# A change to a kernel

A Trainium2 kernel in Tile for eight cores. Each change is traced through the code before it is run; then its result is given, and at the end why.

## The inputs

From the reference program:

~~~python
kernel_name = 'mk_flamingo_gated_d2_seqx_r8_9332f6'
~~~

The reference program's inputs, by name, type and shape, before any split over the cores:

~~~text
x: bfloat16 [16, 128, 128]
ctx_512: bfloat16 [16, 77, 64]
g_xattn: bfloat16 [2]
g_ffn: bfloat16 [2]
L0_xattn_Wq: bfloat16 [128, 128]
L0_xattn_Wkv: bfloat16 [256, 64]
L0_xattn_Wo: bfloat16 [128, 128]
L0_ffn_gate_w: bfloat16 [128, 8]
L0_ffn_w1: bfloat16 [8, 128, 512]
L0_ffn_w2: bfloat16 [8, 512, 128]
L1_xattn_Wq: bfloat16 [128, 128]
L1_xattn_bq: bfloat16 [128]
L1_xattn_Wk: bfloat16 [64, 128]
L1_xattn_bk: bfloat16 [128]
L1_xattn_Wv: bfloat16 [64, 128]
L1_xattn_bv: bfloat16 [128]
L1_xattn_Wo: bfloat16 [128, 128]
L1_xattn_bo: bfloat16 [128]
L1_ffn_Wr: bfloat16 [8, 128]
L1_ffn_br: bfloat16 [8]
L1_ffn_W1: bfloat16 [8, 512, 128]
L1_ffn_b1: bfloat16 [8, 512]
L1_ffn_W2: bfloat16 [8, 128, 512]
L1_ffn_b2: bfloat16 [8, 128]
L1_ffn_gamma: bfloat16 [128]
L1_ffn_beta: bfloat16 [128]
~~~

## The kernel

This version passes the check below. Parts that the changes do not touch are left out, as marked.

~~~python
import random
from concourse import mybir
import concourse.bass as bass
F = mybir.dt.float32
B = mybir.dt.bfloat16
AF = mybir.ActivationFunctionType
OP = mybir.AluOpType
AX = mybir.AxisListType
ET = mybir.EngineType
MESH = ("core_a", "core_b", "hbm")
GROUPS = [list(range(8))]
BANKS = 7
CAPS = {"a": 6, "h": 4, "y": 2, "m": 3}
LAT = {"PE": 0.2, "DVE": 0.16, "ACT": 0.13, "POOL": 0.2, "LOAD": 0.0, "NET": 0.0}
WARM, COLD = 5.0, 1.6
ROUNDS = 3000
BACK = 6.0
SHIFT = 0.25
def input_shard_spec():
    return {
        "x": (MESH, None, None),
        "ctx_512": (MESH, None, None),
        "L1_ffn_W1": (MESH, None, None),
        "L1_ffn_W2": (MESH, None, None),
        "L1_ffn_b1": (MESH, None),
    }
class Bank:
    def __init__(self, plan, shape, dt, cls):
        self.plan, self.shape, self.dt, self.cls = plan, shape, dt, cls
        self.users, self.index, self.tile = [], None, None
    def __getitem__(self, k):
        if self.tile is None:
            self.plan.bank_n += 1
            self.tile = self.plan.psum.tile(self.shape, self.dt, name="k%d" % self.plan.bank_n,
                                            offset=2048 * self.index)
        return self.tile[k]
class Op:
    def __init__(self, eng, dur, fn, r, w, at, lead):
        self.eng, self.dur, self.fn, self.r, self.w, self.at, self.lead = eng, dur, fn, r, w, at, lead
        self.deps, self.succ, self.prio, self.end = set(), [], 0.0, None
        self.alts, self.tiled, self.shift = [(eng, dur, fn)], False, 0.0
        self.hold = 0.0
class Plan:
    def __init__(self, psum):
        self.psum, self.ops, self.bank_n = psum, [], 0
        self.lead, self.filler = 0.0, None
        self.last_w, self.readers = {}, {}
    def bank(self, shape, dt=F, cls="m"):
        return Bank(self, shape, dt, cls)
    def op(self, eng, dur, fn, r=(), w=(), at=0.0):
        o = Op(eng, dur, fn, r, w, at, self.lead)
        for k in r:
            if k in self.last_w:
                o.deps.add(self.last_w[k])
            self.readers.setdefault(k, []).append(o)
        for k in w:
            if k in self.last_w:
                o.deps.add(self.last_w[k])
            o.deps.update(self.readers.get(k, ()))
            self.last_w[k] = o
            self.readers[k] = []
        o.deps.discard(o)
        for k in list(r) + list(w):
            if isinstance(k, Bank) and o not in k.users:
                k.users.append(o)
        self.ops.append(o)
        return o
    def either(self, alts, r=(), w=(), at=0.0):
        o = self.op(*alts[0], r=r, w=w, at=at)
        o.alts = list(alts)
        return o
    def schedule(self, lead):
        for o in self.ops:
            o.end, o.wait, o.ready = None, len(o.deps), max(o.at, o.hold)
            o.rank = o.prio + lead * o.lead + o.shift
            for k in o.banks:
                k.index = None
        free, order, kind = {}, [], None
        banks = [[0.0, None, 0] for _ in range(BANKS)]
        todo = [o for o in self.ops if not o.wait]
        while todo:
            ready = []
            for o in todo:
                base, new = o.ready, o.fresh
                if new:
                    cls = new[0].cls
                    used = sum(1 for s in banks if s[1] is not None and s[1].cls == cls)
                    slots = sorted(s[0] for s in banks if s[1] is None)
                    if used + len(new) > CAPS[cls] or len(slots) < len(new):
                        continue
                    base = max(base, slots[len(new) - 1])
                best = None
                for eng, dur, fn in o.alts:
                    t = max([base, free.get(eng, 0.0)] + [d.end + (LAT[d.eng] if d.eng != eng or eng != "PE" else 0.0)
                                                          for d in o.deps])
                    if best is None or t + dur < best[0] + best[2] - 1e-9:
                        best = (t, eng, dur, fn)
                ready.append((best[0], o, best))
            if not ready:
                return None
            t0 = min(x[0] for x in ready) + 0.05
            t, o, (_, o.eng, o.dur, o.fn) = max((x for x in ready if x[0] <= t0), key=lambda x: x[1].rank)
            if o.fresh:
                slots = sorted((i for i in range(BANKS) if banks[i][1] is None), key=lambda i: banks[i][0])
                for k, i in zip(o.fresh, slots):
                    k.index = i
                    banks[i][1:] = k, len(k.users)
            dur = o.dur
            if o.eng == "PE":
                dur *= COLD if t < WARM else 1.0
                if o.tiled != kind:
                    dur += 0.1
                kind = o.tiled
            o.start, o.end = t, t + dur
            free[o.eng] = o.end
            todo.remove(o)
            order.append(o)
            for n in o.succ:
                n.wait -= 1
                if not n.wait:
                    todo.append(n)
            for s in banks:
                if s[1] is not None and o in s[1].users:
                    s[2] -= 1
                    if not s[2]:
                        s[0], s[1] = o.end + 0.1, None
        self.order = order
        return max(o.end for o in order) + 0.02 * sum(o.end for o in self.marks)
    def blockers(self):
        before, last = {}, {}
        for o in self.order:
            before[o] = last.get(o.eng)
            last[o.eng] = o
        pairs, o = [], max(self.ops, key=lambda o: o.end)
        while o is not None:
            dep = max(o.deps, key=lambda d: d.end + (LAT[d.eng] if d.eng != o.eng or o.eng != "PE" else 0.0), default=None)
            at = 0.0 if dep is None else dep.end + (LAT[dep.eng] if dep.eng != o.eng or o.eng != "PE" else 0.0)
            p = before[o]
            if p is not None and p.end > at + 0.02:
                pairs.append((p, o))
            o = dep
        return pairs
    def improve(self, rounds):
        rng = random.Random(1)
        best, lead = None, 0.0
        for n in range(12):
            got = self.schedule(0.5 * n)
            if got is not None and (best is None or got < best):
                best, lead = got, 0.5 * n
        def keep():
            for o in self.ops:
                o.was = o.start
            return self.blockers()
        self.schedule(lead)
        pairs = keep()
        for n in range(rounds):
            some = rng.sample(self.ops, rng.choice((1, 2, 3)))
            pair = rng.choice(pairs) if pairs and n % 3 else None
            if pair:
                some = list(dict.fromkeys(list(pair) + some[1:]))
            old = [(o.shift, o.hold) for o in some]
            if pair and rng.random() < 0.6:
                p, o = pair
                p.hold = o.was + rng.uniform(-0.4, 0.6)
            elif pair:
                pair[0].shift = pair[1].rank - pair[0].rank + pair[0].shift - rng.uniform(0.1, 2.0)
            for o in some[2:] if pair else some:
                if rng.random() < 0.5:
                    o.shift = rng.gauss(0.0, 2.5)
                elif rng.random() < 0.3:
                    o.hold = 0.0
                else:
                    o.hold = o.was + rng.uniform(0.0, 1.0) ** 2 * 4.0
            got = self.schedule(lead)
            if got is not None and got <= best + 1e-9:
                best = got
                pairs = keep()
            else:
                for o, x in zip(some, old):
                    o.shift, o.hold = x
        self.schedule(lead)
        return best
    def prepare(self):
        for o in self.ops:
            for d in o.deps:
                d.succ.append(o)
        for o in reversed(self.ops):
            o.prio = o.dur + max([s.prio + LAT[o.eng] for s in o.succ], default=0.0)
            o.banks = list(dict.fromkeys(k for k in list(o.r) + list(o.w) if isinstance(k, Bank)))
            o.marks = any(isinstance(k, tuple) and k[0] in ("x", "yo") for k in o.w)
            o.fresh = [k for k in o.banks if k.users[0] is o]
        self.marks = [o for o in self.ops if o.marks]
    def run(self):
        self.prepare()
        self.improve(ROUNDS)
        last = 0.6
        for o in self.order:
            if o.eng == "PE":
                step = 0.053 if o.start < WARM else 0.033
                for _ in range(int((o.start - last) / step + (0.5 if o.start < WARM else -3.0))):
                    self.filler()
                last = o.end
            if o.fn is not None:
                o.fn()
def mm(n, f32=False):
    return n / 1950.0 * (4 if f32 else 1)
def dv(n):
    return (n + 62) / 960.0
def ac(n):
    return (n + 62) / 1200.0
def kernel(tc, ins, outs):
    nc = tc.nc
    V, S, G, T = nc.vector, nc.scalar, nc.gpsimd, nc.tensor
    with tc.sbuf_pool(name="c", bufs=1) as cp, tc.psum_pool(name="pm", bufs=1) as pm, \
            tc.manual_schedule(engines={ET.PE, ET.DVE, ET.Activation, ET.Pool, ET.SP}):
        P = Plan(pm)
        op, bank = P.op, P.bank
        num = [0]
        def ct(shape, dt, name):
            num[0] += 1
            return cp.tile(shape, dt, name="%s_%d" % (name, num[0]))
        queue = [0.0, 0.0]
        def ld(name, shape, src, dur=0.06, t=None):
            if t is None:
                t = ct(shape, B, name)
                dst = t[:]
            else:
                dst = t
            nc.sync.dma_start(out=dst, in_=src)
            queue[1] = max(queue[0] + 1.0, queue[1]) + dur
            queue[0] += 0.38
            op("LOAD", 0.0, None, w=[name], at=queue[1] + 0.95)
            return t
        def row(name, n, p=128):
            return ins[name][:].unsqueeze(0).broadcast_to([p, n])
        S.preload_act_table(AF.Exp)
        xin = ld("xin", [128, 2, 128], ins["x"][:, :, :].rearrange("b p f -> p b f"), 0.36)
        wkv0 = ld("wkv0", [128, 2, 64], ins["L0_xattn_Wkv"][:, :].rearrange("(t p) f -> p t f", t=2), 0.18)
        ctx = ld("ctx", [77, 2, 64], ins["ctx_512"][:, :, :].rearrange("b p f -> p b f"), 0.11)
        wq0 = ld("wq0", [128, 128], ins["L0_xattn_Wq"][:, :], 0.18)
        W1s = ld("W1s", [128, 4, 128], ins["L1_ffn_W1"][0, :, :].rearrange("(p c) d -> p c d", c=4), 0.4)
        b1s = ld("b1s", [128, 4], ins["L1_ffn_b1"][0, :].rearrange("(p c) -> p c", c=4))
        gb = ct([128, 4], B, "gb")
        ld("gb0", None, row("g_xattn", 2), t=gb[:, 0:2])
        ld("gb1", None, row("g_ffn", 2), t=gb[:, 2:4])
        wo0 = ld("wo0", [128, 128], ins["L0_xattn_Wo"][:, :], 0.18)
        W2s = ld("W2s", [128, 512], ins["L1_ffn_W2"][0, :, :], 0.4)
        wk1 = ld("wk1", [64, 128], ins["L1_xattn_Wk"][:, :], 0.09)
        bk1 = ld("bk1", [128, 1], ins["L1_xattn_bk"][:].unsqueeze(1))
        wv1 = ld("wv1", [64, 128], ins["L1_xattn_Wv"][:, :], 0.09)
        bv1 = ld("bv1", [77, 128], row("L1_xattn_bv", 128, 77), 0.11)
        gw0 = ld("gw0", [128, 8], ins["L0_ffn_gate_w"][:, :])
        w1 = ct([128, 8, 512], B, "w1")
        w2 = ct([128, 8, 4, 128], B, "w2")
        w1v = ins["L0_ffn_w1"][:, :, :].rearrange("e d f -> d e f")
        w2v = ins["L0_ffn_w2"][:, :, :].rearrange("e (p c) d -> p e c d", c=4)
        for k in range(2):
            ld("w1%d" % k, None, w1v[:, 4 * k:4 * k + 4], 1.59, t=w1[:, 4 * k:4 * k + 4])
            ld("w2%d" % k, None, w2v[:, 4 * k:4 * k + 4], 1.59, t=w2[:, 4 * k:4 * k + 4])
        wq1 = ld("wq1", [128, 128], ins["L1_xattn_Wq"][:, :], 0.18)
        bq1 = ld("bq1", [128, 1], ins["L1_xattn_bq"][:].unsqueeze(1))
        wo1 = ld("wo1", [128, 128], ins["L1_xattn_Wo"][:, :], 0.18)
        bo1 = ld("bo1", [128, 128], row("L1_xattn_bo", 128), 0.18)
        wr1 = ld("wr1", [8, 128], ins["L1_ffn_Wr"][:, :])
        br1 = ld("br1", [128, 8], row("L1_ffn_br", 8))
        b2 = ld("b2", [8, 128], ins["L1_ffn_b2"][:, :])
        gam = ld("gam", [128, 128], row("L1_ffn_gamma", 128), 0.18)
        bet = ld("bet", [128, 128], row("L1_ffn_beta", 128), 0.18)
        idb = ct([128, 128], B, "idb")
        hone = ct([128, 4], B, "hone")
        idn = ct([128, 128], B, "idn")
        idf = ct([128, 128], F, "idf")
        hm = ct([128, 4, 4], F, "hm")
        hmask = ct([128, 4], F, "hmask")
        mhalf = ct([128, 1], F, "mhalf")
        va = [ct([77, 2, 16, 9], B, "va%d" % l) for l in range(2)]
        sts = ct([128, 10, 9], F, "sts")
        fill = pm.tile([128, 128], F, name="fill", offset=2048 * 7)
        P.filler = lambda: T.matmul(fill[:, 0:64], idb[:], idb[:, 0:64], start=True, stop=True)
        def c_idb():
            G.memset(idb[:], 0.0)
            G.affine_select(idb[:], idb[:], pattern=[[-1, 128]], compare_op=OP.not_equal, fill=1.0, base=0,
                            channel_multiplier=1)
        def c_hm():
            G.memset(hm[:], 8.0 ** -0.5)
            G.affine_select(hm[:], hm[:], pattern=[[-32, 4], [-8, 4]], compare_op=OP.is_ge, fill=0.0, base=0,
                            channel_multiplier=1)
            G.affine_select(hm[:], hm[:], pattern=[[32, 4], [8, 4]], compare_op=OP.is_ge, fill=0.0, base=7,
                            channel_multiplier=-1)
        def c_sts():
            G.memset(sts[:], 0.0)
            G.memset(sts[:, :, 8], 128 * 1e-5)
            G.memset(mhalf[:], -0.5)
# ... lines 294 to 298 left out
        op("POOL", 0.5, lambda: G.tensor_scalar(idn[:], idb[:], -1.0, None, op0=OP.mult), r=["idb"], w=["idn"])
        op("POOL", 0.23, lambda: G.tensor_copy(idf[:], idb[:]), r=["idb"], w=["idf"], at=4.6)
        op("POOL", 0.27, lambda: G.memset(va[1][:], 1.0), w=["va1"], at=4.9)
        op("DVE", 0.09, lambda: V.tensor_reduce(hmask[:], hm[:].rearrange("p i j -> p j i"), axis=AX.X, op=OP.add),
           r=["hm"], w=["hmask"])
        op("POOL", 0.13, lambda: G.tensor_scalar(hone[:], hmask[:], 8.0 ** 0.5, None, op0=OP.mult), r=["hmask"],
           w=["hone"], at=5.0)
# ... lines 306 to 309 left out
        wr1T = ct([128, 8], F, "wr1T")
        def tr(src, n, cols, rid, key, bshape, pieces, dst, view=lambda a: a, at=0.0):
            k = bank(bshape, B)
            op("PE", sum(mm(n) for _ in pieces), lambda: [T.transpose(k[d], s, rid) for s, d in pieces],
               r=(src if isinstance(src, list) else [src]) + ["idb"], w=[k], at=at)
            P.either([("ACT", ac(cols), lambda: S.copy(dst[:], view(k[:]))),
                      ("DVE", dv(cols), lambda: V.tensor_copy(dst[:], view(k[:])))], r=[k], w=[key])
        A_ = slice(None)
# ... lines 318 to 321 left out
        tr("wo0", 128, 128, idb[:], "wo0T", [128, 128], [(wo0[:], A_)], wo0T)
        tr("wr1", 8, 8, idb[:8, :8], "wr1T", [128, 8], [(wr1[:], A_)], wr1T)
        gw0f = ct([128, 8], F, "gw0f")
        op("POOL", 0.13, lambda: G.tensor_copy(gw0f[:], gw0[:]), r=["gw0"], w=["gw0f"])
        tg = ct([128, 4], F, "tg")
        op("ACT", 0.1, lambda: S.activation(tg[:], gb[:], AF.Tanh), r=["gb0", "gb1"], w=["tg"])
        tgh = ct([128, 1], F, "tgh")
        op("POOL", 0.17, lambda: G.tensor_scalar(tgh[:], tg[:, 2:3], 0.5, None, op0=OP.mult), r=["tg"], w=["tgh"])
        bk1f = ct([128, 1], F, "bk1f")
        op("POOL", 0.13, lambda: G.tensor_scalar(bk1f[:], bk1[:], 8.0 ** -0.5, None, op0=OP.mult), r=["bk1"],
           w=["bk1f"])
        bqf = ct([128, 1], F, "bqf")
        op("POOL", 0.13, lambda: G.tensor_copy(bqf[:], bq1[:]), r=["bq1"], w=["bq1f"], at=6.0)
        wo1f = ct([128, 128], F, "wo1f")
        op("POOL", 0.23, lambda: G.tensor_copy(wo1f[:], wo1[:]), r=["wo1"], w=["wo1f"])
        b2f = ct([8, 128], F, "b2f")
        op("POOL", 0.23, lambda: G.tensor_copy(b2f[:], b2[:]), r=["b2"], w=["b2f"])
        tbo, tgam, tbet = [ct([128, 128], F, n) for n in ("tbo", "tgam", "tbet")]
        for n, t, s, c in (("tbo", tbo, bo1, 1), ("tgam", tgam, gam, 3), ("tbet", tbet, bet, 3)):
            op("POOL", 0.57, lambda t=t, s=s, c=c: G.tensor_scalar(t[:], s[:], tg[:, c:c + 1], None, op0=OP.mult),
               r=["tg", {"tbo": "bo1", "tgam": "gam", "tbet": "bet"}[n]], w=[n])
        rsum, soff = ct([128, 4], F, "rsum"), ct([128, 4], F, "soff")
        W1b = ct([128, 4, 128], B, "W1b")
        wsum = ct([128, 4, 64], F, "wsum")
        n, x = 64, W1s[:]
        while n:
            y = wsum[:, :, 0:n] if n > 1 else rsum[:].unsqueeze(2)
            op("POOL", 0.09 + 0.0037 * n, lambda x=x, y=y, n=n: G.tensor_tensor(y, x[:, :, 0:n], x[:, :, n:2 * n], op=OP.add),
               r=["W1s"], w=["rsum"])
            n, x = n // 2, wsum[:]
        op("POOL", 0.13, lambda: G.tensor_scalar(rsum[:], rsum[:], -SHIFT, None, op0=OP.mult), r=["rsum"], w=["rsum"])
        op("POOL", 0.13, lambda: G.tensor_tensor(soff[:], rsum[:], b1s[:], op=OP.add), r=["rsum", "b1s"], w=["soff0"])
        op("POOL", 0.13, lambda: G.tensor_scalar(soff[:], soff[:], 1.0 / (128 * SHIFT), None, op0=OP.mult),
           r=["soff0"], w=["soff"])
        op("POOL", 1.0, lambda: G.tensor_tensor(W1b[:], W1s[:], soff[:].unsqueeze(2).broadcast_to([128, 4, 128]),
                                                op=OP.add), r=["soff", "W1s"], w=["W1b"])
        wmine = ct([128, 8, 128], B, "wmine")
        wall = ct([128, 8, 1024], B, "wall")
        for k in range(2):
            tr("W1b" if k == 0 else "W2s", 128, 512, idb[:], "wmine%d" % k, [128, 4, 128],
               [(W1b[:, c] if k == 0 else W2s[:, c:512:4], (A_, c)) for c in range(4)],
               wmine[:, 4 * k:4 * k + 4], at=BACK)
        yo = [ct([128, 128], B, "yo") for _ in range(2)]
        every = [ct([64, 8, 2, 128], B, "every") for _ in range(2)]
        shared = tc.collective(replica_groups=GROUPS, sems=3, shared_outs=[wall[:], every[0][:], every[1][:]])
        cc = shared.__enter__()
        def gather(k, dst, src, pat, sizes=None):
            cc.remote_dma_broadcast_einops(dst, src, remote_sem=cc.sems[k], repeat=pat, sizes=sizes)
            cc.wait_inc(cc.sems[k], 16, acquire=[dst])
        op("POOL", 0.1, lambda: gather(0, wall[:], wmine[:].rearrange("p c f -> p (c f)"), "R p f -> S p R f"),
           r=["wmine0", "wmine1"], w=["sent"], at=13.0)
        op("NET", 7.0, None, r=["sent"], w=["wall"])
        lnk = [0]
        def ln(xkey, xt):
            k = lnk[0]
            lnk[0] += 1
            mv, rs = ct([128, 2], F, "mv"), ct([128, 1], F, "rs")
            op("DVE", 0.2, lambda: V.bn_stats(sts[:, k, 0:6], xt), r=[xkey, "sts"], w=[("st", k)])
            op("DVE", 0.08, lambda: V.bn_aggr(mv[:], sts[:, k]), r=[("st", k)], w=[("mv", k)])
            op("POOL", 0.51, lambda: G.tensor_tensor(rs[:], mv[:, 1:2], mhalf[:], op=OP.pow), r=[("mv", k), "mhalf"],
               w=[("rs", k)])
            return k, mv, rs
        def kv_prep(wkT, wvT, keys, bk, bv, l):
            kps, vps = bank([128, 2, 77]), bank([77, 2, 128])
            op("PE", mm(154), lambda: T.matmul(kps[:], wkT, ctxT[:], start=True, stop=True), r=[keys[0], "ctxT"],
               w=[kps], at=BACK if l else 0.0)
            km = [ct([128, 4, 77], B, "km") for _ in range(2)]
            if bk is not None:
# ... lines 390 to 396 left out
                    op("DVE", 0.4, lambda b=b: V.tensor_tensor(
                        km[b][:], kps[:, b].unsqueeze(1).broadcast_to(mb), hmask[:].unsqueeze(2).broadcast_to(mb),
                        op=OP.mult), r=[kps, "hmask"], w=[("km", l, b)])
# ... lines 400 to 407 left out
            def g():
                src = vps[:].rearrange("p b (h d) -> p b h d", d=8)
                if bv is None:
                    S.copy(va[l][:, :, :, 0:8], src)
                else:
                    V.tensor_tensor(va[l][:, :, :, 0:8], src, bv.rearrange("p (h d) -> p h d", d=8).unsqueeze(1)
                                    .broadcast_to([77, 2, 16, 8]), op=OP.add)
            op("DVE" if bv is not None else "ACT", 0.33, g, r=[vps, "va%d" % l, keys[2]] + (["bv1"] if l else []), w=[("va", l)])
            return km
        def attention(l, b, xkey, xt, wqT, wqk, bq, km, wof, wofk, tgc, reskey, res, xout):
# ... lines 418 to 420 left out
            op("DVE", 0.23, lambda: V.tensor_scalar(xn[:], xt, mv[:, 0:1], rs[:], op0=OP.subtract, op1=OP.mult),
               r=[xkey, ("mv", k), ("rs", k)], w=[u + ("xn",)])
# ... lines 423 to 433 left out
                          ("DVE", 0.26, lambda: V.tensor_scalar(qT[:], qp[:], bqf[:], None, op0=OP.add))],
# ... lines 435 to 438 left out
                def scores(i0=i0):
                    for j in range(4):
                        for i in range(i0, i0 + 2):
                            q = slice(32 * i, 32 * i + 32)
                            T.matmul(sp[i][:, j], qT[q], km[b][q, j], start=True, stop=True)
                op("PE", 0.17, scores, r=[u + ("qT",)] + kk, w=sp[i0:i0 + 2] + [("scores", l, b, i0)]).tiled = True
# ... lines 445 to 449 left out
            for i0 in (0, 2):
                tp = [bank([77, 4, 128], cls="a") for _ in range(2)]
                def st(tp=tp, i0=i0):
                    for j in range(4):
                        for i in range(2):
                            q = slice(32 * (i0 + i), 32 * (i0 + i) + 32)
                            T.matmul(tp[i][:, j], km[b][q, j], qT[q], start=(j == 0), stop=False)
                op("PE", 0.26, st, r=[u + ("qT",), ("scores", l, b, 2)] + kk, w=tp).tiled = True
                for i in range(2):
                    def aug(tp=tp, i0=i0, i=i):
                        for j in range(4):
                            T.matmul(tp[i][:, j], ms[i0 + i][:, j:j + 1].broadcast_to([128, 77]), idn[:], start=False,
                                     stop=(j == 3))
                    op("PE", 4 * mm(128), aug, r=[u + ("m", i0 + i), "idn"], w=[tp[i]])
                    op("ACT", ac(512), lambda tp=tp, i=i, n=4 * (i0 + i): S.activation(e[:, n:n + 4], tp[i][:], AF.Exp),
                       r=[tp[i], ("table", l)], w=[u + ("e", i0 + i), ("exp", l, b, i0 + i)])
            ob = bank([128, 16, 9])
            for i in range(4):
                op("PE", 0.1, lambda i=i: [T.matmul(ob[:, h], e[:, h], va[l][:, b, h], start=True, stop=True)
                                            for h in range(4 * i, 4 * i + 4)], r=[u + ("e", i), ("va", l)], w=[ob])
            rz, o, ot = ct([128, 16], F, "rz"), ct([128, 128], F, "o"), ct([128, 128], F, "ot")
            op("DVE", 0.17, lambda: V.reciprocal(rz[:], ob[:, :, 8]), r=[ob], w=[u + ("rz",)])
            op("DVE", 0.2, lambda: V.tensor_tensor(o[:].rearrange("p (h d) -> p h d", d=8), ob[:, :, 0:8],
                                                   rz[:].unsqueeze(2).broadcast_to([128, 16, 8]), op=OP.mult),
               r=[ob, u + ("rz",)], w=[u + ("o",)])
            t2, yp = bank([128, 128]), bank([128, 128])
            op("PE", 0.13, lambda: T.transpose(t2[:], o[:], idf[:]), r=[u + ("o",), "idf"], w=[t2])
            P.either([("ACT", ac(128), lambda: S.copy(ot[:], t2[:])), ("DVE", dv(128), lambda: V.tensor_copy(
                ot[:], t2[:]))], r=[t2], w=[u + ("ot",)])
            op("PE", 0.27, lambda: T.matmul(yp[:], ot[:], wof[:], start=True, stop=True), r=[u + ("ot",), wofk],
               w=[yp])
            op("DVE", 0.26, lambda: V.scalar_tensor_tensor(xout[:], yp[:], tgc, res, op0=OP.mult, op1=OP.add),
               r=[yp, "tg", reskey], w=[("x", 2 * l + 1, b)])
        def moe_front(l, b, xt):
            xkey = ("x", 2 * l + 1, b)
            u = ("f", l, b)
            k, mv, rs = ln(xkey, xt)
            xnm, xb, xf = ct([128, 128], F, "xnm"), ct([128, 128], B, "xb"), ct([128, 128], F, "xf")
            op("DVE", 0.26, lambda: V.tensor_scalar(xnm[:], xt, mv[:, 0:1], rs[:], op0=OP.subtract, op1=OP.mult),
               r=[xkey, ("mv", k), ("rs", k)], w=[u + ("xnm",)])
            t1 = bank([128, 128])
            op("PE", 0.13, lambda: T.transpose(t1[:], xnm[:], idf[:]), r=[u + ("xnm",), "idf"], w=[t1])
            xbop = [("DVE", dv(128), lambda: V.tensor_scalar(xb[:], t1[:], SHIFT if l else 0.0, None, op0=OP.add))]
            if l == 0:
                xbop.insert(0, ("ACT", ac(128), lambda: S.copy(xb[:], t1[:])))
            P.either(xbop, r=[t1], w=[u + ("xb",)])
            P.either([("ACT", ac(128), lambda: S.copy(xf[:], t1[:])), ("DVE", dv(128), lambda: V.tensor_copy(
                xf[:], t1[:]))], r=[t1], w=[u + ("xf",)])
            return u, xnm, xb, xf
        def gate(u, xf, gwf, gk, brb, tgc):
            lp = bank([128, 8])
            lg, mx, sm = ct([128, 8], F, "lg"), ct([128, 8], F, "mx"), ct([128, 1], F, "sm")
            th, mk, cb = ct([128, 8], F, "th"), ct([128, 8], F, "mk"), ct([128, 8], F, "cb")
            op("PE", 0.15, lambda: T.matmul(lp[:], xf[:], gwf[:], start=True, stop=True), r=[u + ("xf",), gk], w=[lp])
            if brb is None:
                op("DVE", 0.08, lambda: V.tensor_copy(lg[:], lp[:]), r=[lp], w=[u + ("lg",)])
            else:
                op("DVE", 0.08, lambda: V.tensor_tensor(lg[:], lp[:], brb[:], op=OP.add), r=[lp, "br1"],
                   w=[u + ("lg",)])
            op("DVE", 0.08, lambda: V.max(mx[:], lg[:]), r=[u + ("lg",)], w=[u + ("mx",)])
            op("DVE", 0.13, lambda: V.tensor_scalar(sm[:], mx[:, 0:1], mx[:, 1:2], -0.5, op0=OP.add, op1=OP.mult),
               r=[u + ("mx",)], w=[u + ("sm",)])
            op("ACT", 0.19, lambda: S.activation(th[:], lg[:], AF.Tanh, bias=sm[:]), r=[u + ("lg",), u + ("sm",)],
               w=[u + ("th",)])
            op("DVE", 0.19, lambda: V.tensor_scalar(mk[:], lg[:], mx[:, 1:2], 0.5 if tgc is None else tgc,
                                                    op0=OP.is_ge, op1=OP.mult),
               r=[u + ("lg",), u + ("mx",), "tgh"], w=[u + ("mk",)])
            op("DVE", 0.08, lambda: V.scalar_tensor_tensor(cb[:], th[:], 1.0, mk[:], op0=OP.add, op1=OP.mult),
               r=[u + ("th",), u + ("mk",)], w=[u + ("cb",)])
            return cb
        def experts(l, b, u, xb, cb, w1c, w2c, acts, prev, dst, dkey, wkeys, mid=None):
            for e in range(8):
                hp = bank([128, 4, 128], cls="h")
                def first(e=e, hp=hp):
                    for c in range(4):
                        T.matmul(hp[:, c], w1c(e, c), xb[:], start=True, stop=True)
# ... lines 526 to 531 left out
                def second(e=e, hs=hs, yp=yp):
                    for c in range(4):
                        T.matmul(yp[:], hs[:, c], w2c(e, c), start=(c == 0), stop=(c == 3))
                op("PE", mm(512), second, r=[u + ("hs", e), wkeys(e)[1]], w=[yp])
                pk, pt = prev if e == 0 else (dkey, dst)
                op("DVE", 0.26, lambda e=e, yp=yp, pt=pt: V.scalar_tensor_tensor(
                    dst[:], yp[:], cb[:, e:e + 1], pt[:], op0=OP.mult, op1=OP.add),
                   r=[yp, u + ("cb",), pk], w=[dkey])
                if e == 3 and mid is not None:
                    mid()
        X = {(n, b): ct([128, 128], F, "x%d%d" % (n, b)) for n in (1, 2, 3) for b in range(2)}
# ... lines 543 to 547 left out
        P.lead = 0.0
# ... lines 549 to 558 left out
        P.lead = 0.0
# ... lines 560 to 562 left out
        for b in range(2):
            P.lead = 1.0 - b
            xr = ct([128, 128], F, "xr")
            P.either([(n, d, lambda b=b, xr=xr, E=E: E.tensor_tensor(xr[:], X[2, b][:], tbo[:], op=OP.add))
                      for n, d, E in (("POOL", 0.41, G), ("DVE", 0.2, V))],
               r=[("x", 2, b), "tbo"], w=[("xr", b)])
            attention(1, b, ("x", 2, b), X[2, b][:], wq1, "wq1", bq1[:], km1, wo1f, "wo1f", tg[:, 1:2], ("xr", b),
                      xr[:], X[3, b])
        def relu(e):
            return [("ACT", ac(512), lambda o, i: S.activation(o, i, AF.Relu)),
                    ("DVE", dv(512), lambda o, i: V.tensor_scalar(o, i, 0.0, None, op0=OP.max))], []
        for b in range(2):
            P.lead = 1.0 - b
            u, xnm, xb, xf = moe_front(1, b, X[3, b][:])
            cb = gate(u, xf, wr1T, "wr1T", br1, None)
            xbt, cbT, acc, t1 = ct([128, 128], F, "xbt"), ct([8, 128], F, "cbT"), ct([128, 128], F, "acc"), \
                ct([128, 128], F, "t1")
            P.either([(n, d, lambda b=b, xbt=xbt, E=E: E.tensor_tensor(xbt[:], X[3, b][:], tbet[:], op=OP.add))
                      for n, d, E in (("POOL", 0.41, G), ("DVE", 0.2, V))],
               r=[("x", 3, b), "tbet"], w=[u + ("xbt",)])
            cp_, bp = bank([8, 128]), bank([128, 128])
            op("PE", 0.05, lambda cp_=cp_, cb=cb: T.transpose(cp_[:], cb[:], idf[:]), r=[u + ("cb",), "idf"], w=[cp_])
            op("DVE", 0.2, lambda cp_=cp_, cbT=cbT: V.tensor_copy(cbT[:], cp_[:]), r=[cp_], w=[u + ("cbT",)])
            op("PE", 0.27, lambda bp=bp, cbT=cbT: T.matmul(bp[:], cbT[:], b2f[:], start=True, stop=True),
               r=[u + ("cbT",), "b2f"], w=[bp])
            def mid(bp=bp, acc=acc, u=u):
                op("DVE", 0.2, lambda: V.tensor_tensor(acc[:], bp[:], acc[:], op=OP.add), r=[bp, u + ("acc",)],
                   w=[u + ("acc",)])
            experts(1, b, u, xb, cb, lambda e, c: wall[:, e, 128 * c:128 * c + 128],
                    lambda e, c: wall[:, e, 512 + 128 * c:640 + 128 * c], relu, (u + ("xnm",), xnm), acc, u + ("acc",),
                    lambda e: ("wall", "wall"), mid)
            k, mv, rs = ln(u + ("acc",), acc[:])
            op("DVE", 0.26, lambda t1=t1, acc=acc, mv=mv: V.scalar_tensor_tensor(
                t1[:], acc[:], mv[:, 0:1], tgam[:], op0=OP.subtract, op1=OP.mult),
               r=[u + ("acc",), ("mv", k), "tgam"], w=[u + ("t1",)])
            op("DVE", 0.26, lambda b=b, t1=t1, rs=rs, xbt=xbt: V.scalar_tensor_tensor(
                yo[b][:], t1[:], rs[:], xbt[:], op0=OP.mult, op1=OP.add),
               r=[u + ("t1",), ("rs", k), u + ("xbt",)], w=[("yo", b)])
            def out(b=b):
                gather(1 + b, every[b][:], yo[b][:], "R (p t) f -> S p R t f", {"p": 64, "t": 2})
                nc.sync.dma_start(out=outs[0][:, :, :].rearrange("(r b) (p t) f -> b p r (t f)", r=8, t=2)[b],
                                  in_=every[b][:].rearrange("p r t f -> p r (t f)"))
# ... lines 605 to 608 left out
~~~

## The check

Each version is built for the chip and then run in the instruction-level simulator with its race detector on. The run must end, and the outputs must be finite and agree with the reference within bounds. A version can fail by a data race, a semaphore race, a deadlock, NaN or inf, wrong values, a read of memory that it has not written, or a refusal by the build. The simulator fills memory that was never written with NaN and refuses most reads of bytes that still belong to an earlier tile. Tile gives a tile its slot at its first write; tiles of one tag take their slots in the order in which the code first writes them, while other ready work may be reordered; a deadlock over slots is found when the kernel is built.

## Change 1, to the kernel above

~~~diff
--- before.py
+++ after.py
@@ -1,4 +1,3 @@
-import random
 from concourse import mybir
 import concourse.bass as bass
 F = mybir.dt.float32
@@ -10,12 +9,27 @@
 MESH = ("core_a", "core_b", "hbm")
 GROUPS = [list(range(8))]
 BANKS = 7
-CAPS = {"a": 6, "h": 4, "y": 2, "m": 3}
 LAT = {"PE": 0.2, "DVE": 0.16, "ACT": 0.13, "POOL": 0.2, "LOAD": 0.0, "NET": 0.0}
 WARM, COLD = 5.0, 1.6
-ROUNDS = 3000
 BACK = 6.0
 SHIFT = 0.25
+ORDER = """
+30 31 29 35 28 32 0 80 113 1 37 81 114 2 39 82 38 40.1 3 41 115 75 83 42 4 5 84 58 76 6 85 59 86 116 7 48 77 34 87
+117 78 8 60 88 118 36 79 61 89 90 94 9 62 10 119 91 63 11 43 50 95 120 33 93 44 64 12 99 96 65 97 13 92 49 66 14 102
+47 67 100 98 122 68 101 121 104 125 103 242 123 105 106 243 69 124 15 107 132 245.1 244 70 127 108 133 126 109 130
+134 110.1 16 128 17 18 51 131 111 19 135 20 55 21 22 112 129 23 71 246 53 147 136 45 54 137 138 46.1 148 324 139 149
+140 146 247 24 141 56 150 25 142 383 143.1 151 57 153 152 154 144 162 145 155 166 194 163 170 26 156 157 195 158 178
+167 160 196 174 159 164 179 52 161 197 165 171 182 27 72.1 168 175 172 169 183 186 73 176 173 74 198 190 187 177 180
+199 191 200.1 184 181 188 209 185 201 192 189 210 202 213 203 193 221 204 214 217 205 249 248 211 206 207 215 218
+250 208 225 251 212 222 229 216 219 226 223 252 220 233 230 227 224 237 234 228 253 231 238 254.1 235 232 255 241
+239 236 256.1 240 257 258 283 259 284 260 263 285 264 261 266 265 268 286 262 269 267 273 271 282.1 270 287 274
+288.1 272 275 289 290 276 291 277 278 294 292 279 293 297 296 280 295 298 281 300 299 302 316 305 301 317 318 332.1
+303 306 307 308 304 319 321 309 310 323 320 311 325 322 312 326 340 327 313 330 336 328 341 314 337.1 344 348 329
+342 345 315 338 331 375 353 349 339 391 333 346 376 354 334 357 343 377 350 358 361 347 355 378 362 335 351 380 352
+365 382 379 356 384 366 359 381 385 363 386 387 395 360 388 399 389 396 403 364 367 390 404 400.1 397 407 368 392
+401 408 398 405 369 412 402 393 409 406 413 416 394 370 410 417 371 420 411 414 421 424 372 418 415 373 425 422 419
+374 426 423 427 428 429 430 431 432 433
+"""
 def input_shard_spec():
     return {
         "x": (MESH, None, None),
@@ -37,9 +51,8 @@
 class Op:
     def __init__(self, eng, dur, fn, r, w, at, lead):
         self.eng, self.dur, self.fn, self.r, self.w, self.at, self.lead = eng, dur, fn, r, w, at, lead
-        self.deps, self.succ, self.prio, self.end = set(), [], 0.0, None
-        self.alts, self.tiled, self.shift = [(eng, dur, fn)], False, 0.0
-        self.hold = 0.0
+        self.deps, self.end = set(), None
+        self.alts, self.tiled = [(eng, dur, fn)], False
 class Plan:
     def __init__(self, psum):
         self.psum, self.ops, self.bank_n = psum, [], 0
@@ -69,42 +82,21 @@
         o = self.op(*alts[0], r=r, w=w, at=at)
         o.alts = list(alts)
         return o
-    def schedule(self, lead):
-        for o in self.ops:
-            o.end, o.wait, o.ready = None, len(o.deps), max(o.at, o.hold)
-            o.rank = o.prio + lead * o.lead + o.shift
-            for k in o.banks:
-                k.index = None
+    def replay(self):
         free, order, kind = {}, [], None
         banks = [[0.0, None, 0] for _ in range(BANKS)]
-        todo = [o for o in self.ops if not o.wait]
-        while todo:
-            ready = []
-            for o in todo:
-                base, new = o.ready, o.fresh
-                if new:
-                    cls = new[0].cls
-                    used = sum(1 for s in banks if s[1] is not None and s[1].cls == cls)
-                    slots = sorted(s[0] for s in banks if s[1] is None)
-                    if used + len(new) > CAPS[cls] or len(slots) < len(new):
-                        continue
-                    base = max(base, slots[len(new) - 1])
-                best = None
-                for eng, dur, fn in o.alts:
-                    t = max([base, free.get(eng, 0.0)] + [d.end + (LAT[d.eng] if d.eng != eng or eng != "PE" else 0.0)
-                                                          for d in o.deps])
-                    if best is None or t + dur < best[0] + best[2] - 1e-9:
-                        best = (t, eng, dur, fn)
-                ready.append((best[0], o, best))
-            if not ready:
-                return None
-            t0 = min(x[0] for x in ready) + 0.05
-            t, o, (_, o.eng, o.dur, o.fn) = max((x for x in ready if x[0] <= t0), key=lambda x: x[1].rank)
-            if o.fresh:
-                slots = sorted((i for i in range(BANKS) if banks[i][1] is None), key=lambda i: banks[i][0])
-                for k, i in zip(o.fresh, slots):
-                    k.index = i
-                    banks[i][1:] = k, len(k.users)
+        for word in ORDER.split():
+            n, _, alt = word.partition(".")
+            o = self.ops[int(n)]
+            o.eng, o.dur, o.fn = o.alts[int(alt or 0)]
+            slots = sorted((i for i in range(BANKS) if banks[i][1] is None), key=lambda i: banks[i][0])
+            t = max([o.at, banks[slots[len(o.fresh) - 1]][0] if o.fresh else 0.0] +
+                    [d.end + (LAT[d.eng] if d.eng != o.eng or o.eng != "PE" else 0.0) for d in o.deps])
+            if o.eng != "LOAD":
+                t = max(t, free.get(o.eng, 0.0))
+            for k, i in zip(o.fresh, slots):
+                k.index = i
+                banks[i][1:] = k, len(k.users)
             dur = o.dur
             if o.eng == "PE":
                 dur *= COLD if t < WARM else 1.0
@@ -113,91 +105,25 @@
                 kind = o.tiled
             o.start, o.end = t, t + dur
             free[o.eng] = o.end
-            todo.remove(o)
             order.append(o)
-            for n in o.succ:
-                n.wait -= 1
-                if not n.wait:
-                    todo.append(n)
             for s in banks:
                 if s[1] is not None and o in s[1].users:
                     s[2] -= 1
                     if not s[2]:
                         s[0], s[1] = o.end + 0.1, None
         self.order = order
-        return max(o.end for o in order) + 0.02 * sum(o.end for o in self.marks)
-    def blockers(self):
-        before, last = {}, {}
-        for o in self.order:
-            before[o] = last.get(o.eng)
-            last[o.eng] = o
-        pairs, o = [], max(self.ops, key=lambda o: o.end)
-        while o is not None:
-            dep = max(o.deps, key=lambda d: d.end + (LAT[d.eng] if d.eng != o.eng or o.eng != "PE" else 0.0), default=None)
-            at = 0.0 if dep is None else dep.end + (LAT[dep.eng] if dep.eng != o.eng or o.eng != "PE" else 0.0)
-            p = before[o]
-            if p is not None and p.end > at + 0.02:
-                pairs.append((p, o))
-            o = dep
-        return pairs
-    def improve(self, rounds):
-        rng = random.Random(1)
-        best, lead = None, 0.0
-        for n in range(12):
-            got = self.schedule(0.5 * n)
-            if got is not None and (best is None or got < best):
-                best, lead = got, 0.5 * n
-        def keep():
-            for o in self.ops:
-                o.was = o.start
-            return self.blockers()
-        self.schedule(lead)
-        pairs = keep()
-        for n in range(rounds):
-            some = rng.sample(self.ops, rng.choice((1, 2, 3)))
-            pair = rng.choice(pairs) if pairs and n % 3 else None
-            if pair:
-                some = list(dict.fromkeys(list(pair) + some[1:]))
-            old = [(o.shift, o.hold) for o in some]
-            if pair and rng.random() < 0.6:
-                p, o = pair
-                p.hold = o.was + rng.uniform(-0.4, 0.6)
-            elif pair:
-                pair[0].shift = pair[1].rank - pair[0].rank + pair[0].shift - rng.uniform(0.1, 2.0)
-            for o in some[2:] if pair else some:
-                if rng.random() < 0.5:
-                    o.shift = rng.gauss(0.0, 2.5)
-                elif rng.random() < 0.3:
-                    o.hold = 0.0
-                else:
-                    o.hold = o.was + rng.uniform(0.0, 1.0) ** 2 * 4.0
-            got = self.schedule(lead)
-            if got is not None and got <= best + 1e-9:
-                best = got
-                pairs = keep()
-            else:
-                for o, x in zip(some, old):
-                    o.shift, o.hold = x
-        self.schedule(lead)
-        return best
     def prepare(self):
         for o in self.ops:
-            for d in o.deps:
-                d.succ.append(o)
-        for o in reversed(self.ops):
-            o.prio = o.dur + max([s.prio + LAT[o.eng] for s in o.succ], default=0.0)
             o.banks = list(dict.fromkeys(k for k in list(o.r) + list(o.w) if isinstance(k, Bank)))
-            o.marks = any(isinstance(k, tuple) and k[0] in ("x", "yo") for k in o.w)
             o.fresh = [k for k in o.banks if k.users[0] is o]
-        self.marks = [o for o in self.ops if o.marks]
     def run(self):
         self.prepare()
-        self.improve(ROUNDS)
+        self.replay()
         last = 0.6
         for o in self.order:
             if o.eng == "PE":
-                step = 0.053 if o.start < WARM else 0.033
-                for _ in range(int((o.start - last) / step + (0.5 if o.start < WARM else -3.0))):
+                step, less = (0.053, 1.5) if o.start < WARM else (0.033, 3.0)
+                for _ in range(int((o.start - last) / step - less)):
                     self.filler()
                 last = o.end
             if o.fn is not None:
@@ -219,7 +145,7 @@
         def ct(shape, dt, name):
             num[0] += 1
             return cp.tile(shape, dt, name="%s_%d" % (name, num[0]))
-        queue = [0.0, 0.0]
+        queue = {"issue": -0.38, "end": 0.0, "done": []}
         def ld(name, shape, src, dur=0.06, t=None):
             if t is None:
                 t = ct(shape, B, name)
@@ -227,9 +153,11 @@
             else:
                 dst = t
             nc.sync.dma_start(out=dst, in_=src)
-            queue[1] = max(queue[0] + 1.0, queue[1]) + dur
-            queue[0] += 0.38
-            op("LOAD", 0.0, None, w=[name], at=queue[1] + 0.95)
+            done = queue["done"]
+            queue["issue"] = max([queue["issue"] + 0.38] + ([done[-8]] if len(done) > 7 else []))
+            queue["end"] = max(queue["issue"] + 1.0, queue["end"]) + dur
+            done.append(queue["end"] + 0.95)
+            op("LOAD", 0.0, None, w=[name], at=done[-1])
             return t
         def row(name, n, p=128):
             return ins[name][:].unsqueeze(0).broadcast_to([p, n])
@@ -254,9 +182,8 @@
         w2 = ct([128, 8, 4, 128], B, "w2")
         w1v = ins["L0_ffn_w1"][:, :, :].rearrange("e d f -> d e f")
         w2v = ins["L0_ffn_w2"][:, :, :].rearrange("e (p c) d -> p e c d", c=4)
-        for k in range(2):
-            ld("w1%d" % k, None, w1v[:, 4 * k:4 * k + 4], 1.59, t=w1[:, 4 * k:4 * k + 4])
-            ld("w2%d" % k, None, w2v[:, 4 * k:4 * k + 4], 1.59, t=w2[:, 4 * k:4 * k + 4])
+        ld("w10", None, w1v[:, 0:4], 1.59, t=w1[:, 0:4])
+        ld("w20", None, w2v[:, 0:4], 1.59, t=w2[:, 0:4])
         wq1 = ld("wq1", [128, 128], ins["L1_xattn_Wq"][:, :], 0.18)
         bq1 = ld("bq1", [128, 1], ins["L1_xattn_bq"][:].unsqueeze(1))
         wo1 = ld("wo1", [128, 128], ins["L1_xattn_Wo"][:, :], 0.18)
@@ -266,6 +193,8 @@
         b2 = ld("b2", [8, 128], ins["L1_ffn_b2"][:, :])
         gam = ld("gam", [128, 128], row("L1_ffn_gamma", 128), 0.18)
         bet = ld("bet", [128, 128], row("L1_ffn_beta", 128), 0.18)
+        ld("w11", None, w1v[:, 4:8], 1.59, t=w1[:, 4:8])
+        ld("w21", None, w2v[:, 4:8], 1.59, t=w2[:, 4:8])
         idb = ct([128, 128], B, "idb")
         hone = ct([128, 4], B, "hone")
         idn = ct([128, 128], B, "idn")
@@ -334,6 +263,8 @@
         op("POOL", 0.13, lambda: G.tensor_copy(bqf[:], bq1[:]), r=["bq1"], w=["bq1f"], at=6.0)
         wo1f = ct([128, 128], F, "wo1f")
         op("POOL", 0.23, lambda: G.tensor_copy(wo1f[:], wo1[:]), r=["wo1"], w=["wo1f"])
+        br1f = ct([128, 8], F, "br1f")
+        op("POOL", 0.13, lambda: G.tensor_copy(br1f[:], br1[:]), r=["br1"], w=["br1f"], at=BACK)
         b2f = ct([8, 128], F, "b2f")
         op("POOL", 0.23, lambda: G.tensor_copy(b2f[:], b2[:]), r=["b2"], w=["b2f"])
         tbo, tgam, tbet = [ct([128, 128], F, n) for n in ("tbo", "tgam", "tbet")]
@@ -369,7 +300,7 @@
             cc.remote_dma_broadcast_einops(dst, src, remote_sem=cc.sems[k], repeat=pat, sizes=sizes)
             cc.wait_inc(cc.sems[k], 16, acquire=[dst])
         op("POOL", 0.1, lambda: gather(0, wall[:], wmine[:].rearrange("p c f -> p (c f)"), "R p f -> S p R f"),
-           r=["wmine0", "wmine1"], w=["sent"], at=13.0)
+           r=["wmine0", "wmine1"], w=["sent"], at=16.2)
         op("NET", 7.0, None, r=["sent"], w=["wall"])
         lnk = [0]
         def ln(xkey, xt):
@@ -467,11 +398,10 @@
             for i in range(4):
                 op("PE", 0.1, lambda i=i: [T.matmul(ob[:, h], e[:, h], va[l][:, b, h], start=True, stop=True)
                                             for h in range(4 * i, 4 * i + 4)], r=[u + ("e", i), ("va", l)], w=[ob])
-            rz, o, ot = ct([128, 16], F, "rz"), ct([128, 128], F, "o"), ct([128, 128], F, "ot")
-            op("DVE", 0.17, lambda: V.reciprocal(rz[:], ob[:, :, 8]), r=[ob], w=[u + ("rz",)])
+            o, ot = ct([128, 128], F, "o"), ct([128, 128], F, "ot")
             op("DVE", 0.2, lambda: V.tensor_tensor(o[:].rearrange("p (h d) -> p h d", d=8), ob[:, :, 0:8],
-                                                   rz[:].unsqueeze(2).broadcast_to([128, 16, 8]), op=OP.mult),
-               r=[ob, u + ("rz",)], w=[u + ("o",)])
+                                                   ob[:, :, 8:9].broadcast_to([128, 16, 8]), op=OP.divide),
+               r=[ob], w=[u + ("o",)])
             t2, yp = bank([128, 128]), bank([128, 128])
             op("PE", 0.13, lambda: T.transpose(t2[:], o[:], idf[:]), r=[u + ("o",), "idf"], w=[t2])
             P.either([("ACT", ac(128), lambda: S.copy(ot[:], t2[:])), ("DVE", dv(128), lambda: V.tensor_copy(
@@ -487,26 +417,26 @@
             xnm, xb, xf = ct([128, 128], F, "xnm"), ct([128, 128], B, "xb"), ct([128, 128], F, "xf")
             op("DVE", 0.26, lambda: V.tensor_scalar(xnm[:], xt, mv[:, 0:1], rs[:], op0=OP.subtract, op1=OP.mult),
                r=[xkey, ("mv", k), ("rs", k)], w=[u + ("xnm",)])
-            t1 = bank([128, 128])
-            op("PE", 0.13, lambda: T.transpose(t1[:], xnm[:], idf[:]), r=[u + ("xnm",), "idf"], w=[t1])
+            t1, t2 = bank([128, 128]), bank([128, 128])
+            for t in (t1, t2):
+                op("PE", 0.13, lambda t=t: T.transpose(t[:], xnm[:], idf[:]), r=[u + ("xnm",), "idf"], w=[t])
             xbop = [("DVE", dv(128), lambda: V.tensor_scalar(xb[:], t1[:], SHIFT if l else 0.0, None, op0=OP.add))]
             if l == 0:
                 xbop.insert(0, ("ACT", ac(128), lambda: S.copy(xb[:], t1[:])))
             P.either(xbop, r=[t1], w=[u + ("xb",)])
-            P.either([("ACT", ac(128), lambda: S.copy(xf[:], t1[:])), ("DVE", dv(128), lambda: V.tensor_copy(
-                xf[:], t1[:]))], r=[t1], w=[u + ("xf",)])
+            P.either([("ACT", ac(128), lambda: S.copy(xf[:], t2[:])), ("DVE", dv(128), lambda: V.tensor_copy(
+                xf[:], t2[:]))], r=[t2], w=[u + ("xf",)])
             return u, xnm, xb, xf
         def gate(u, xf, gwf, gk, brb, tgc):
             lp = bank([128, 8])
             lg, mx, sm = ct([128, 8], F, "lg"), ct([128, 8], F, "mx"), ct([128, 1], F, "sm")
             th, mk, cb = ct([128, 8], F, "th"), ct([128, 8], F, "mk"), ct([128, 8], F, "cb")
-            op("PE", 0.15, lambda: T.matmul(lp[:], xf[:], gwf[:], start=True, stop=True), r=[u + ("xf",), gk], w=[lp])
-            if brb is None:
-                op("DVE", 0.08, lambda: V.tensor_copy(lg[:], lp[:]), r=[lp], w=[u + ("lg",)])
-            else:
-                op("DVE", 0.08, lambda: V.tensor_tensor(lg[:], lp[:], brb[:], op=OP.add), r=[lp, "br1"],
-                   w=[u + ("lg",)])
-            op("DVE", 0.08, lambda: V.max(mx[:], lg[:]), r=[u + ("lg",)], w=[u + ("mx",)])
+            if brb is not None:
+                op("PE", 0.06, lambda: T.matmul(lp[:], idf[:], brb[:], start=True, stop=False), r=["br1f", "idf"], w=[lp])
+            op("PE", 0.15, lambda: T.matmul(lp[:], xf[:], gwf[:], start=brb is None, stop=True), r=[u + ("xf",), gk],
+               w=[lp])
+            op("DVE", 0.08, lambda: V.max(mx[:], lp[:]), r=[lp], w=[u + ("mx",)])
+            op("DVE", 0.08, lambda: V.tensor_copy(lg[:], lp[:]), r=[lp], w=[u + ("lg",)])
             op("DVE", 0.13, lambda: V.tensor_scalar(sm[:], mx[:, 0:1], mx[:, 1:2], -0.5, op0=OP.add, op1=OP.mult),
                r=[u + ("mx",)], w=[u + ("sm",)])
             op("ACT", 0.19, lambda: S.activation(th[:], lg[:], AF.Tanh, bias=sm[:]), r=[u + ("lg",), u + ("sm",)],
@@ -574,7 +504,7 @@
         for b in range(2):
             P.lead = 1.0 - b
             u, xnm, xb, xf = moe_front(1, b, X[3, b][:])
-            cb = gate(u, xf, wr1T, "wr1T", br1, None)
+            cb = gate(u, xf, wr1T, "wr1T", br1f, None)
             xbt, cbT, acc, t1 = ct([128, 128], F, "xbt"), ct([8, 128], F, "cbT"), ct([128, 128], F, "acc"), \
                 ct([128, 128], F, "t1")
             P.either([(n, d, lambda b=b, xbt=xbt, E=E: E.tensor_tensor(xbt[:], X[3, b][:], tbet[:], op=OP.add))
~~~

### Trace

1. The diff, hunk by hunk.
   - The `random` import, `CAPS`, `ROUNDS`, the search (`schedule`, `blockers`, `improve`) and the `Op` fields `succ`, `prio`, `shift` and `hold` go. `ORDER` and `replay` fix the issue order, the engine choice and the PSUM bank index.
   - `run` changes the filler count into `fill` (offset 2048*7).
   - `ld` changes only modelled times. The loads `w11` and `w21` move behind `bet`.
   - `br1f` [128,8] fp32 is new. The gather's `at` becomes 16.2.
   - `rz` goes, and one divide reads `ob` twice.
   - `moe_front` gets a second transpose bank, `t2`.
   - `gate` adds a bias matmul into `lp`, and `V.max` reads `lp`.
   - The layer 1 call passes `br1f`.

2. Do the numbers in `ORDER` match the new op list? The loads are 0 (`xin`) to 27 (`w21`), with `wq1` 17, `br1` 22 and `w11` 26. Four omitted constants fit 28 to 31, then `idn` 32, `idf` 33, `va1` 34, `hmask` 35 and `hone` 36. The transposes end with `wo0` 43/44 and `wr1` 45/46, then `gw0f` 47, `tg` 48, `bqf` 51, `wo1f` 52, `br1f` 53 and `b2f` 54. The order has "7 48", "14 102 47", "18 51" and "22 ... 53", each after its load. The seven `wsum` adds are 58 to 64 and stand after 4. The numbering includes the new `br1f`.

3. The tail is a middle-to-last check. Layer 1 per `b` has 3 ln + 1 + 2 transposes + 2 copies = 8, gate 8, `xbt` 1, bias path 3, experts 32, `mid` 1, ln 3, two closing ops and one output op: 59. From 316 this gives 316..374 and 375..433, and the list ends at 433. Then 332 and 391 are `xbt`, an `either`; "332.1" names its DVE choice. The count closes.

4. Could the list issue a reader before its writer? `replay` computes `d.end + ...` over all `o.deps`; an unissued dependency has `end` None and the build would stop there. The spot checks agree: 53 before 324, 33 before 324, 320 and 321 after 319, 325 after 323, 326 and 327 after 325. The left-out ops cannot be checked singly, and no early reader appears among the printed ones.

5. Does dropping `CAPS` give two live banks one index? `slots` holds only entries with `banks[i][1] is None`, and an entry is freed when the last of `k.users` has been issued. A shortage would index past the list at `slots[len(o.fresh) - 1]`. The indices 0 to 6 leave bank 7 to `fill`. A reused bank's accesses are issued after the earlier bank's last user, and Tile draws the semaphores for that reuse, so no aliasing follows.

6. The bias matmul for `b=0` is 324, issued very early ("148 324 139"), and for `b=1` it is 383. `lp` stays open until 325 and 327. Can another group spoil it? Its bank is held until the copy to `lg`, since `lp` has the users 324, 325, 326 and 327. The Trainium skill's PSUM page says `first_mm` clears bits only in its own 2 KiB bank and the quadrants written; no other tile has that bank meanwhile. 324 starts with `start=True`, and 325 has `start=brb is None` = False and adds. `idf.T @ br1f` with K=128 gives [128,8] with the bias on each row. The operands are fp32, and `br1f` is filled from all 128 broadcast rows.

7. In layer 0 `brb` is None, so the single matmul starts and stops. `V.max(mx[:], lp[:])` reads eight fp32 PSUM columns on VectorE, which may read PSUM, and the copy fills `lg` before `sm`, `th` and `mk` use the results. The values equal those of the old add. No race is left: both reads list `lp`.

8. `t1` and `t2` receive the same fp32 transpose of `xnm`. `xb` reads `t1` and `xf` reads `t2`, so the two readers are in different banks, which the PSUM collision rule favours. The loop lambda binds `t=t`, and the readers' `t2` is a local that is not rebound.

9. The divide: `ob[:, :, 0:8]` and `ob[:, :, 8:9].broadcast_to([128, 16, 8])` are both PSUM tensor inputs of one `V.tensor_tensor`. Who writes them? Four matmul ops over `h` 0..15 write all nine columns; the ninth column of `va` is the memset one, so the divisor is a sum of exponentials and positive. The shapes agree at [128,16,8], and fp32 goes to SBUF `o`. The former `reciprocal` times `ob` is the same quotient.

10. Is that operand pair legal? The Trainium skill's PSUM page allows at most one PSUM tensor input to a VectorE instruction and says the chip reads the second as zeros without an error. On silicon the divisor would be 0 and `o` non-finite. The page names no refusal by the tools, and the check is run in the simulator, whose stated behaviours (NaN for unwritten memory, stale-tile refusal, written bits) do not include this substitution. This is a real hazard that no printed line closes; whether the check sees it stays open.

11. Loads: `w11` and `w21` still fill `w1[:, 4:8]` and `w2[:, 4:8]`, and the keys are unchanged. The order places 26 and 27 last among the loads, but the DMAs are issued at `ld`, so only readers could suffer; the `experts` keys for them are partly left out. `at=16.2` affects only modelled time.

12. Fillers read `idb`. The first PE op in the list is 37, after 28 to 31 have all been issued, and `idb` has been traced first. A negative filler count gives an empty `range`. The removed `rz` had one reader, which goes with it.

13. Engine order and the collective: 73 (gather) follows 70 and "72.1", the writers of `wmine`, and 74 follows 73. The outputs 374 and 433 use semaphores 1 and 2 in that order. No semaphore of the collective changes its increments or waits, and each new producer precedes its consumer, so no cycle is visible.

14. Weighing: order, bank indices, accumulation and shapes all close. The riskiest new access is the divide's second PSUM input, closed for data by the four `ob` matmuls and `r=[ob]`, but not for the engine's operand rule. If it counts, the first failure is non-finite values, or a refusal. The forecast is a pass, with that doubt kept in the number.

Verdict before the run: it passes the check (chance of passing: 60 in 100).

### Result

The version was refused by the build.

~~~text
AssertionError: tensor_tensor: in0 and in1 cannot both be in PSUM; an instruction reads at most one non-scalar input from PSUM (copy one to SBUF first)
~~~

## Trying a fix

Step 10 found it: in `V.tensor_tensor` with `OP.divide`, in0 is `ob[:, :, 0:8]` and in1 is `ob[:, :, 8:9]`, both in PSUM. The divisor needs an SBUF copy, made inside the same op so that the numbers in `ORDER` stay valid.

~~~diff
--- before.py
+++ after.py
@@ -399,8 +399,10 @@
                 op("PE", 0.1, lambda i=i: [T.matmul(ob[:, h], e[:, h], va[l][:, b, h], start=True, stop=True)
                                             for h in range(4 * i, 4 * i + 4)], r=[u + ("e", i), ("va", l)], w=[ob])
-            o, ot = ct([128, 128], F, "o"), ct([128, 128], F, "ot")
-            op("DVE", 0.2, lambda: V.tensor_tensor(o[:].rearrange("p (h d) -> p h d", d=8), ob[:, :, 0:8],
-                                                   ob[:, :, 8:9].broadcast_to([128, 16, 8]), op=OP.divide),
-               r=[ob], w=[u + ("o",)])
+            rz, o, ot = ct([128, 16], F, "rz"), ct([128, 128], F, "o"), ct([128, 128], F, "ot")
+            def divide():
+                V.tensor_copy(rz[:], ob[:, :, 8])
+                V.tensor_tensor(o[:].rearrange("p (h d) -> p h d", d=8), ob[:, :, 0:8],
+                                rz[:].unsqueeze(2).broadcast_to([128, 16, 8]), op=OP.divide)
+            op("DVE", 0.37, divide, r=[ob], w=[u + ("o",)])
             t2, yp = bank([128, 128]), bank([128, 128])
             op("PE", 0.13, lambda: T.transpose(t2[:], o[:], idf[:]), r=[u + ("o",), "idf"], w=[t2])
~~~

The divide now reads one PSUM input and the SBUF tile `rz`, whose copy precedes it on VectorE with Tile's ordering. The op count is unchanged, so `ORDER` still fits; `rz` adds 64 bytes per partition for each attention call, as before the change. The longer modelled time can alter filler counts only. What remains is whether `OP.divide` is accepted and a fault in code not reached before the refusal, which weighs little. Chance of passing: 85 in 100.

The patched version stopped with an error in the simulator.

~~~text
concourse.bass_interp.WorkerFailure: Worker process crashed during simulation: 1 (exit code 1), 2 (exit code 1), 3 (exit code 1), 4 (exit code 1), 5 (exit code 1), 6 (exit code 1), 7 (exit code 1), 8 (exit code 1)
Worker 1 raised NotImplementedError: DVE TensorTensor wait:S[DVE_88]>=19 out=[dt.float32@o_81_219_set:[[128, 128], [1, 128]]] in=[dt.float32@k23_563_set:[[144, 128], [9, 16], [1, 8]], dt.float32@rz_80_218_set:[[16, 128], [1, 16], [0, 8]]] op=AluOpType.divide  update:S[DVE_88]++1 layer=timed_kernel: divide has no VectorE implementation on trn2 (neuron-cc rejects it); use GpSimd
(The other workers' errors are in this exception's `raised`, and on stderr.)
~~~

### A second try, on top of the first

The first try's cause was right: its refusal is gone, and a second fault of the same line shows. All eight workers stop; worker 1's message says that `divide` has no VectorE implementation on trn2. Its operands are `o_81` as output, `k23` with steps 144, 9 and 1, which is `ob[:, :, 0:8]`, and `rz_80` with a last step of 0, the broadcast divisor. The change brought in `OP.divide` in place of a reciprocal and a product, and the first patch kept it. GpSimd, which the message suggests, cannot read `ob` in PSUM. The repair has to supply the quotient by VectorE operations that exist: `V.reciprocal` into `rz`, then `OP.mult`, as the passing version had. Both stay in one op, so `ORDER` keeps its numbers. No other printed line uses `OP.divide`.

~~~diff
--- before.py
+++ after.py
@@ -401,7 +401,7 @@
             rz, o, ot = ct([128, 16], F, "rz"), ct([128, 128], F, "o"), ct([128, 128], F, "ot")
             def divide():
-                V.tensor_copy(rz[:], ob[:, :, 8])
+                V.reciprocal(rz[:], ob[:, :, 8])
                 V.tensor_tensor(o[:].rearrange("p (h d) -> p h d", d=8), ob[:, :, 0:8],
-                                rz[:].unsqueeze(2).broadcast_to([128, 16, 8]), op=OP.divide)
+                                rz[:].unsqueeze(2).broadcast_to([128, 16, 8]), op=OP.mult)
             op("DVE", 0.37, divide, r=[ob], w=[u + ("o",)])
             t2, yp = bank([128, 128]), bank([128, 128])
~~~

Both instructions now have the operands and operations of the version that passed, and each reads one PSUM input. The kernel was built whole in the last run, so `ORDER`, the bank indices and the tile space hold. Not yet simulated are the later new lines: the bias matmul held open in `lp`, `V.max` from PSUM and the second transpose. Steps 6 to 8 found them sound, so a small doubt remains. Chance of passing: 92 in 100.

The patched version passed the check.

The passing run confirms both repairs: one PSUM input for each VectorE instruction, and no `divide`. It was not run on a chip. The patch cures the fault and gives up the fused divide, while the single op, `ORDER` and the rest of change 1 stay. The first try's "can alter filler counts only" is false: `slots` is sorted by modelled end times, so bank indices may shift too.

## Why change 1 failed

The build enforces the limit that the Trainium skill's PSUM page states for VectorE: an instruction may take at most one tensor input from PSUM. The page adds that the chip reads a second as zeros. A divisor broadcast to [128, 16, 8] is a tensor input and not a [P, 1] pointer scalar. Before the change the multiply took its second input from `rz`, an SBUF tile.

The second rule is about the operation and comes from the simulator's message: VectorE on trn2 has no `divide`, wherever the operands lie. The builder did not stop the version with one PSUM input for this, so the fault showed only in the simulator. `V.reciprocal` followed by a product had kept these lines clear of that rule as well.

On a chip. The build refuses this version, so no program exists and nothing reaches a chip.

The trace in hindsight. Step 10 held the cause and let it go. It cited the limit, saw that both inputs are `ob`, and then argued that the page "names no refusal by the tools". Step 14 named a refusal as a possible first failure and still forecast a pass.

The check lists "a refusal by the build" among the ways to fail. Even with no refusal for the two PSUM inputs, a pass needed the simulator to ignore the rule altogether and also to have a VectorE `divide`, which by its message it has not.

Step 9 judged the divide by shapes and values and called it the same quotient. That settled neither where the operands may lie nor whether VectorE has the operation, and the first try carried the second question into its forecast. The removed lines, a reciprocal into SBUF and a product, pointed to an answer for both.

Step 11 says that `at=16.2` affects only modelled time. That is false too: `replay` picks bank indices by modelled times, and `run` counts fillers from them. This did not cause the failure.

The numbering in step 2 and the count in step 3 hold.

To carry over. When a change fuses two VectorE instructions into one, check the memory of each tensor input and whether the engine has the operation: two slices of the same PSUM tile, one of them broadcast to full shape, already break the limit of one PSUM tensor input, and `divide` has no VectorE implementation on trn2.
